# A change to a kernel

A Trainium2 kernel in raw Bass. Each change is traced through the code before it is run; then its result is given, and at the end why.

## The inputs

From the reference program:

~~~python
kernel_name = 'mk_adaln_d1_jaxref_r8_ad3f20'
_drawn_inputs = setup_inputs
def setup_inputs(seed: int=0):
    np.random.seed(seed)
    _w = jnp.asarray
    def _L0_attn_setup():
        import jax, jax.numpy as jnp
        import numpy as np
        NUM_HEADS = 16
        LN_EPS = 1e-05
        key = jax.random.key(seed)
        ks = jax.random.split(key, 5)
        B, S, E = (4, 128, 128)
        x = jax.random.normal(ks[0], (B, S, E), dtype=jnp.float32)
        Wq = jax.random.normal(ks[1], (E, E), dtype=jnp.float32) * E ** (-0.5)
        Wk = jax.random.normal(ks[2], (E, E), dtype=jnp.float32) * E ** (-0.5)
        Wv = jax.random.normal(ks[3], (E, E), dtype=jnp.float32) * E ** (-0.5)
        Wo = jax.random.normal(ks[4], (E, E), dtype=jnp.float32) * E ** (-0.5)
        gamma = jnp.ones((E,), dtype=jnp.float32)
        beta = jnp.zeros((E,), dtype=jnp.float32)
        return {'x': x, 'Wq': Wq, 'Wk': Wk, 'Wv': Wv, 'Wo': Wo, 'gamma': gamma, 'beta': beta}
    _L0_attn_in = _L0_attn_setup()
    def _L0_ffn_setup():
        import jax, jax.numpy as jnp
        import numpy as np
        E, K = (8, 2)
        key = jax.random.key(seed)
        ks = jax.random.split(key, 5)
        B, S, H, I = (2, 128, 128, 512)
        scale_h = 1.0 / np.sqrt(H)
        scale_i = 1.0 / np.sqrt(I)
        return {'hidden_states': jax.random.normal(ks[0], (B, S, H), jnp.float32), 'conf_w': jax.random.normal(ks[1], (E, H), jnp.float32) * 0.1 * scale_h, 'conf_b': jnp.zeros((E,), jnp.float32), 'gate_w': jax.random.normal(ks[2], (E, I, H), jnp.float32) * scale_h, 'up_w': jax.random.normal(ks[3], (E, I, H), jnp.float32) * scale_h, 'down_w': jax.random.normal(ks[4], (E, H, I), jnp.float32) * scale_i, 'wealth': jnp.ones((E,), jnp.float32)}
    _L0_ffn_in = _L0_ffn_setup()
    _L0_c = _w((lambda *s: np.random.randn(*s).astype(np.float32) * 0.05)(8, 128))
    _L0_wmod = _w((lambda *s: np.random.randn(*s).astype(np.float32) * 0.05)(128, 6 * 128) * 128 ** (-0.5))
    _d = {'L0_attn_x': _L0_attn_in['x'], 'L0_attn_Wq': _L0_attn_in['Wq'], 'L0_attn_Wk': _L0_attn_in['Wk'], 'L0_attn_Wv': _L0_attn_in['Wv'], 'L0_attn_Wo': _L0_attn_in['Wo'], 'L0_attn_gamma': _L0_attn_in['gamma'], 'L0_attn_beta': _L0_attn_in['beta'], 'L0_ffn_conf_w': _L0_ffn_in['conf_w'], 'L0_ffn_conf_b': _L0_ffn_in['conf_b'], 'L0_ffn_gate_w': _L0_ffn_in['gate_w'], 'L0_ffn_up_w': _L0_ffn_in['up_w'], 'L0_ffn_down_w': _L0_ffn_in['down_w'], 'L0_ffn_wealth': _L0_ffn_in['wealth'], 'L0_c': _L0_c, 'L0_wmod': _L0_wmod}
    _x0 = _d['L0_attn_x']
    _d['L0_attn_x'] = jax.random.normal(jax.random.fold_in(jax.random.key(seed), 1), (8, 512, 128), dtype=_x0.dtype)
    del _x0
    return _d
def setup_inputs(seed=0):
    import zlib
    import numpy as np
    out = dict(_drawn_inputs(seed))
    spreads = {'L0_attn_gamma': (1.0, 0.2),
     'L0_attn_beta': (0.0, 0.33),
     'L0_ffn_conf_b': (0.0, 0.1),
     'L0_ffn_wealth': (1.0, 0.2)}
    factors = {}
    for name, (base, spread) in spreads.items():
        noise = np.random.default_rng([zlib.crc32(name.encode()), seed]).standard_normal(out[name].shape)
        drawn = base * np.exp(spread * noise) if base else spread * noise
        out[name] = jnp.asarray(drawn.astype(out[name].dtype))
    for name, factor in factors.items():
        out[name] = (out[name] * factor).astype(out[name].dtype)
    return out
~~~

## The kernel

This version passes the check below. Parts that the changes do not touch are left out, as marked.

~~~python
from contextlib import ExitStack
import concourse.bass as bass
from concourse import mybir
ALU = mybir.AluOpType
ACT = mybir.ActivationFunctionType
AX = mybir.AxisListType
F32 = mybir.dt.float32
BF16 = mybir.dt.bfloat16
I32 = mybir.dt.int32
P = 128
B = 8
S = 512
E = 128
H = 16
D = E // H
TB = S // P
G = 4
J = H // G
NT = B * TB
# ... lines 20 to 24 left out
STEPS = B * G
# ... lines 26 to 29 left out
UNITS = 10
NBANKS, TBANKS = 4, 2
CHUNKS = (0, 1, 3, 2)
NX = 8
FF = 512
FC = FF // P
REGION = B * S + P
ROW = 132
TOK = B * S
FTILES = (2 * TOK) // P + NX - 1
PAIR = 2 * TB
YROWS = 2 * TOK + 2 * NX * P + TB
XROWS = NX * REGION + NX * P
U = 6
# ... lines 44 to 49 stand in the diff
        return [(0, k, 3, 512)]
    if k < 8:
# ... lines 52 to 65 left out
def adaln_attention_moe(nc, x, cT, wmod, wqT, wkT, wvT, woT, gamma, beta,
# ... lines 67 to 69 left out
    xd = nc.dram_tensor("dispatched", [XROWS, ROW], F32, kind="Internal").ap()
    yd = nc.dram_tensor("expert_out", [YROWS, E], F32, kind="Internal").ap()
    with ExitStack() as ctx:
        def sb(name, shape, dt=F32):
            return ctx.enter_context(nc.sbuf_tensor(name, shape, dt))
        sems = {}
        def sem(name):
            sems[name] = ctx.enter_context(nc.semaphore(name))
            return sems[name]
        psN = ctx.enter_context(nc.psum_tensor("psN", [P, NBANKS, 512], F32))
        psT = ctx.enter_context(nc.psum_tensor("psT", [P, TBANKS, 512], F32))
        psO = ctx.enter_context(nc.psum_tensor("psO", [P, 512], F32))
        psM = ctx.enter_context(nc.psum_tensor("psM", [P, 512], F32))
        xall = sb("xall", [P, B, TB, E])
# ... lines 84 to 88 left out
        vaug = sb("vaug", [P, TB, H, 32])
# ... lines 90 to 97 left out
        on = sb("on", [P, TB, E])
        onn = sb("onn", [P, TB, E])
        lnT = sb("lnT", [P, S])
        proj = sb("proj", [P, TB, E])
# ... lines 102 to 110 left out
        stO = sb("stO", [P, TB, 6])
        mvO = sb("mvO", [P, TB, 2])
# ... lines 113 to 125 left out
        modbc = sb("modbc", [P, B, 4, E])
# ... lines 127 to 138 left out
        ones = sb("ones", [P, P])
        before_t = sb("before_t", [P, P])
        padtok = sb("padtok", [P, 2 * NX], I32)
# ... lines 142 to 145 left out
        rows = sb("rows", [P, TB, ROW])
        xn2 = sb("xn2", [P, TB, E])
        h2T = sb("h2T", [P, S])
        st2 = sb("st2", [P, TB, 6])
        mv2 = sb("mv2", [P, TB, 2])
        vare2 = sb("vare2", [P, TB])
        rstd2 = sb("rstd2", [P, TB])
        en = sb("en", [P, TB, NX])
        bids, masked_b, t2, t3, first, second, both = (
            sb(n, [P, TB, NX]) for n in ("bids", "masked_b", "t2", "t3", "first", "second", "both"))
        taken = sb("taken", [P, TB + 1, NX])
# ... lines 157 to 161 left out
        base = sb("base", [P, NX])
# ... lines 163 to 165 left out
        thr = sb("thr", [P, NT])
        jv_i = sb("jv_i", [P, FTILES], I32)
        jv = sb("jv", [P, FTILES])
        part_i = sb("part_i", [P, 1], I32)
        part = sb("part", [P, 1])
        ntile = sb("ntile", [P, NX])
# ... lines 172 to 177 stand in the diff
        dsc = [sb(f"dsc{i}", [P, 4]) for i in range(U)]
        dest = [sb(f"dest{i}", [P, 1], I32) for i in range(U)]
        ew_in, fc_in = sem("ew_in"), sem("fc_in")
        f_zero, f_const, f_chain = sem("f_zero"), sem("f_const"), sem("f_chain")
        sr_chain, rsr_chain, rsr_ready, xr_ready = sem("sr_chain"), sem("rsr_chain"), sem("rsr_ready"), sem("xr_ready")
        h2_chain, h2_ready, h2T_full, h2T_ready = sem("h2_chain"), sem("h2_ready"), sem("h2T_full"), sem("h2T_ready")
        z_full, z_ready = sem("z_full"), sem("z_ready")
# ... lines 185 to 190 stand in the diff
        xgT_full, xgT_ready, ew_ready, g_full, u_full, sg_ready, hh_ready = (
            sem("xgT_full"), sem("xgT_ready"), sem("ew_ready"), sem("g_full"), sem("u_full"), sem("sg_ready"),
            sem("hh_ready"))
        y_full, dsc_chain, y_ready = sem("y_full"), sem("dsc_chain"), sem("y_ready")
        y_out = [sem(f"y_out{i}") for i in range(U)]
        yp_in = [sem(f"yp_in{i}") for i in range(B)]
        second_ready, c2_chain, fin_ready = sem("second_ready"), sem("c2_chain"), sem("fin_ready")
        fin_out = sem("fin_out")
        c_in, wm_in, w_in = sem("c_in"), sem("wm_in"), sem("w_in")
        x_in = [sem(f"x_in{b}") for b in range(B)]
        zeroed, ident_ready, consts_ready, vaug_set = sem("zeroed"), sem("ident_ready"), sem("consts_ready"), sem("vaug_set")
        c_exp, c_silu, c_chain = sem("c_exp"), sem("c_silu"), sem("c_chain")
        modT_full, modT_ready, mod8_full, mod8_chain, mod8_ready = (
            sem("modT_full"), sem("modT_ready"), sem("mod8_full"), sem("mod8_chain"), sem("mod8_ready"))
# ... lines 205 to 215 left out
        m_in = [sem(f"m_in{g}") for g in range(G)]
        t_full, exp_done, masked = sem("t_full"), sem("exp_done"), sem("masked")
        pv_done, oT_ready, og_full, og_rec, og_done = (
            sem("pv_done"), sem("oT_ready"), sem("og_full"), sem("og_rec"), sem("og_done"))
        so_chain, rso_chain, rso_ready, onn_ready = sem("so_chain"), sem("rso_chain"), sem("rso_ready"), sem("onn_ready")
        lnT_full, lnT_ready, wo_full, proj_ready, x1_ready = (
            sem("lnT_full"), sem("lnT_ready"), sem("wo_full"), sem("proj_ready"), sem("x1_ready"))
        out_done = sem("out_done")
        banks = [psN[:, i] for i in range(NBANKS)] + [psT[:, i] for i in range(TBANKS)]
        psG, psU, psX = banks[0:2], banks[2:4], banks[5][:, 0:P]
        psY = psO[:, 0:E]
        psF = banks[0:4]
        abs8, clamp8, sign8 = (probs[0:B, 1, i * 4 * E:(i + 1) * 4 * E].rearrange("p (i e) -> p i e", i=4)
# ... lines 229 to 235 stand in the diff
        space_q = [qst_all[:].rearrange("p g j s -> p (g j s)").bitcast(F32), 0]
        def carve(space, *shape):
# ... lines 238 to 245 left out
            return v.rearrange("p (" + " ".join(names) + ") -> p " + " ".join(names),
                               **dict(zip(names, shape)))
# ... lines 248 to 262 stand in the diff
              for b in range(B)]
        def slots_of(b):
            return slots_last if isinstance(b, int) and b == B - 1 else slots
        passed = {e: sem(f"passed_{e}") for e in ("sp", "pe", "dve", "pool")}
        def hold(name, eng, s, value):
            eng.wait_ge(s, value)
            if not isinstance(value, int):
                eng.sem_inc(passed[name], 1)
        def step_at(b, g, n):
            return b + (g + n) // G, (g + n) % G
        def has_earlier(b):
            return not (isinstance(b, int) and b == 0)
# ... lines 275 to 292 left out
        def _(sp):
# ... lines 294 to 325 left out
            def step(b, g):
# ... lines 327 to 336 left out
                if isinstance(b, int) and 1 <= G * b + g <= 6:
                    for i in (2 * (G * b + g - 1), 2 * (G * b + g - 1) + 1):
                        dst, src = ((gu_w[:, :, 0], gateT), (gu_w[:, :, 1], upT), (down_w, downT))[i // 4]
                        e = slice(i % 4 * (NX // 4), (i % 4 + 1) * (NX // 4))
                        sp.dma_start(dst[:, e], src[:, e]).then_inc(ew_in, 16)
# ... lines 342 to 344 left out
            for g in range(G):
                sp.wait_ge(consts_ready, g + 1)
# ... lines 347 to 349 left out
            def tile_in(i, u):
                j = U * i + u
                if not (isinstance(i, int) and i == 0):
                    hold("sp", sp, xgT_full, j - U + 1)
# ... lines 354 to 372 stand in the diff
                tile_in(TURNS - 1, u)
            pairs_in(sp, 0)
            for b in range(B):
                sp.wait_ge(fin_ready, b + 1)
                sp.dma_start(out[b].rearrange("(n p) e -> p n e", p=P), xall[:, b]).then_inc(fin_out, 16)
            sp.wait_ge(fin_out, 16 * B)
        @block.tensor
        def _(pe):
            bank = [None]
            def take(free=None):
                if bank[0] is not None:
                    pe.wait_ge(*bank[0])
                bank[0] = free
# ... lines 386 to 407 left out
            def values(b, g, c):
# ... lines 409 to 415 left out
                base, stride, _ = probs_block(blk)
# ... lines 417 to 422 left out
            def turn_values(b, g):
                take((og_done, 4 * b + g + 1))
                pe.wait_ge(oT_ready, 4 * b + g + 1)
                for n in range(TB):
                    mm = pe.transpose(psM[:, n * P:(n + 1) * P], oT[:, n * P:(n + 1) * P], identf[:])
                mm.then_inc(og_full, 1)
# ... lines 429 to 450 left out
            def turn_attn(b):
                take((lnT_ready, b + 1))
                pe.wait_ge(onn_ready, b + 1)
                for n in range(TB):
                    mm = pe.transpose(psM[:, n * P:(n + 1) * P], onn[:, n, :], identf[:])
                mm.then_inc(lnT_full, 1)
            def project_o(b):
                take((proj_ready, b + 1))
                for n in range(TB):
                    mm = pe.matmul(psM[:, n * P:(n + 1) * P], lnT[:, n * P:(n + 1) * P], wo[:], start=True, stop=True)
                mm.then_inc(wo_full, 1)
# ... lines 462 to 464 left out
            def turn_h(b):
                if h_bank(b) is psM:
                    take((h2T_ready, b + 1))
                pe.wait_ge(h2_ready, b + 1)
                for n in range(TB):
                    mm = pe.transpose(h_bank(b)[:, n * P:(n + 1) * P], rows_of(b)[:, n, 0:E], identf[:])
                mm.then_inc(h2T_full, 1)
            def experts(b):
# ... lines 473 to 482 left out
            def rank(b):
                if h_bank(b) is psM:
                    take((r_chain, LINKS * b + 21))
                else:
                    pe.wait_ge(z_ready, b + 1)
                pe.wait_ge(taken_chain, 5 * b + 6)
# ... lines 489 to 494 stand in the diff
                        nat(*step_at(b, g, 2), k)
                    if k < UNITS:
                        scores(b, g, k)
                    if k == 1 and g == 2 and has_batch(b - 2):
                        rank(b - 2)
# ... lines 500 to 525 left out
                        if g == 1 and k == 6:
                            project_v(b + 1)
# ... lines 528 to 533 stand in the diff
            for i in range(2):
                mm = pe.matmul(psM[:, i * B:(i + 1) * B], wm[:, i * E:(i + 1) * E], csil[:], start=True, stop=True)
            mm.then_inc(modT_full, 1)
            take((mod8_chain, 1))
            pe.matmul(psM[0:B, :], csil[:], wm[:, 2 * E:6 * E], start=True, stop=True).then_inc(mod8_full, 1)
# ... lines 539 to 560 left out
            all_steps(step)
            L = B - 1
# ... lines 563 to 579 stand in the diff
                if not (isinstance(i, int) and j == 0):
                    pe.wait_ge(xgT_ready, j)
                pe.transpose(psX, xg[u][:, 0:E], identf[:]).then_inc(xgT_full, 1)
            def gate_up(i, u):
                j, par = U * i + u, u % 2
# ... lines 585 to 593 left out
            def down(i, u):
# ... lines 595 to 597 left out
                if not (isinstance(i, int) and j == 0):
                    pe.wait_ge(y_ready, j)
                for c in range(FC):
                    mm = pe.matmul(psY, hh[par][:, c * P:(c + 1) * P], down_w[:, bass.ds(e, 1), c, :],
                                   start=(c == 0), stop=(c == FC - 1))
# ... lines 603 to 619 stand in the diff
        @block.scalar
        def _(act):
            act.wait_ge(c_in, 16)
            nc.scalar.activation(cse[:], cs[:], ACT.Exp, scale=-1.0).then_inc(c_exp, 1)
            def h_norm(b, tiles=range(TB)):
                if 0 in tiles:
                    act.wait_ge(rsr_ready, b + 1)
                    if has_earlier(b):
                        act.wait_ge(h2_ready, b)
# ... lines 629 to 643 left out
            def o_norm(b, tiles=range(TB)):
# ... lines 645 to 692 left out
            def keep_attn(b):
                act.wait_ge(lnT_full, b + 1)
                nc.scalar.activation(lnT[:], psM[:], ACT.Identity, scale=gam[:, 0:1], bias=bet[:, 0:1]
                                     ).then_inc(lnT_ready, 1)
# ... lines 697 to 699 left out
            def keep_h(b):
                act.wait_ge(h2T_full, b + 1)
                if has_earlier(b):
                    act.wait_ge(z_full, b)
                nc.scalar.activation(h2T[:], h_bank(b)[:], ACT.Copy).then_inc(h2T_ready, 1)
            def keep_z(b):
                act.wait_ge(z_full, b + 1)
                if has_earlier(b):
                    act.wait_ge(r_chain, LINKS * (b - 1) + 1 if isinstance(b, int) else LINKS * b)
                nc.scalar.activation(en[:].rearrange("p n e -> p (n e)"), h_bank(b)[:, 0:TB * NX], ACT.Exp, scale=-1.0
                                     ).then_inc(z_ready, 1)
            def exp_bids(b):
                act.wait_ge(r_chain, LINKS * b + 16)
                nc.scalar.activation(edbid[:], dbid[:], ACT.Exp).then_inc(ed_ready, 1)
# ... lines 714 to 757 left out
            for b in range(EARLY):
                keep_spread(b, psT[:, b % TBANKS])
            keep_max(0, 0)
            shift_in(1)
            high(1, q_full, qparts, q_hi)
# ... lines 763 to 776 stand in the diff
                if not (isinstance(i, int) and j < 2):
                    act.wait_ge(u_full, j - 1)
                nc.scalar.activation(ew[par][:].rearrange("p k f -> p (k f)"),
                                     gu_w[:, bass.ds(e, 1)].rearrange("p o k f -> p (o k f)"), ACT.Copy).then_inc(ew_ready, 1)
            def silu(i, u):
                j, par = U * i + u, u % 2
                act.wait_ge(g_full, j + 1)
                if not (isinstance(i, int) and j < 2):
                    act.wait_ge(hh_ready, j - 1)
                nc.scalar.activation(sg[par], psG[par], ACT.Silu).then_inc(sg_ready, 1)
            def at(i, u):
                return i + u // U, u % U
            def turn(i, last=False):
                for u in range(LAST if last else U):
                    if not (last and u == LAST - 1):
                        keep_weights(*at(i, u + 1))
                    silu(i, u)
# ... lines 794 to 802 stand in the diff
            for b in range(B):
                act.wait_ge(yp_in[b], 16)
# ... lines 805 to 809 left out
        def _(dve):
# ... lines 811 to 819 left out
            def stats(src, s6, chain, tiles):
                for n in tiles:
                    V.bn_stats(s6[:, n, :], src[:, n, :]).then_inc(chain, 1)
            def mean_var(s6, m2, chain, b, used):
                if used is not None and has_earlier(b):
                    hold("dve", dve, used, b)
                hold("dve", dve, chain, 8 * b + 4)
                for n in range(TB):
                    V.bn_aggr(m2[:, n, :], s6[:, n, :]).then_inc(chain, 1)
            def norm(src, m2, rs, dst, done, tiles):
                for n in tiles:
                    last = V.tensor_scalar(dst[:, n, :], src[:, n, :], m2(n), rs(n), ALU.subtract, ALU.mult)
                if TB - 1 in tiles:
                    last.then_inc(done, 1)
# ... lines 834 to 870 left out
            def normalise(b, g):
# ... lines 872 to 880 left out
            def gate_out(b):
                dve.wait_ge(wo_full, b + 1)
                if not (isinstance(b, int) and b == 0):
                    dve.wait_ge(x1_ready, b)
                nc.vector.tensor_tensor(proj[:], psM[:].rearrange("p (n e) -> p n e", n=TB),
                                        modbc[:, b, 0:1, :].broadcast_to([P, TB, E]), ALU.mult).then_inc(proj_ready, 1)
            def h_stats(b, tiles):
                hold("dve", dve, x1_ready, b + 1)
                stats(xall[:, b], st2, sr_chain, tiles)
            def over(ap, shape):
                return ap.unsqueeze(2).broadcast_to(shape)
            grid = [P, TB, NX]
            def route(b, i):
# ... lines 894 to 963 left out
            def step(b, g):
                for k in range(NAT):
# ... lines 966 to 1012 left out
                    if has_batch(b - 1):
                        if g == 1:
                            if k == 2:
                                hold("dve", dve, og_done, 4 * b)
                                stats(on, stO, so_chain, (0, 1))
                            if k == 3:
                                stats(on, stO, so_chain, (2, 3))
                            if k == 4:
# ... lines 1021 to 1031 stand in the diff
            nc.vector.tensor_copy(modT[:, 0, :], psM[:, 0:B]).then_inc(modT_ready, 1)
            dve.wait_ge(mod8_full, 1)
            nc.vector.tensor_copy(mod8[:].rearrange("p i e -> p (i e)"), psM[0:B, :]).then_inc(mod8_chain, 1)
# ... lines 1035 to 1051 left out
            for i in (0, 3):
                nc.vector.scalar_tensor_tensor(out=mod8[:, i, :], in0=sign8[:, i, :], scalar=-1.0, in1=clamp8[:, i, :],
                                               op0=ALU.add, op1=ALU.mult).then_inc(mod8_chain, 1)
            nc.vector.tensor_scalar_add(mod8[:, 2, :], mod8[:, 2, :], 1.0).then_inc(mod8_chain, 1)
            dve.wait_ge(mod8_chain, 10)
            nc.vector.nop().then_inc(mod8_ready, 1)
# ... lines 1058 to 1060 left out
            for dst, src in ((pri, pri_i), (base, base_i), (thr, thr_i), (jv, jv_i), (part, part_i), (tok, tok_i)):
                link(V.tensor_copy(dst[:], src[:]))
# ... lines 1063 to 1068 stand in the diff
            for k in range(NAT):
                maxima(0, 0, k)
# ... lines 1071 to 1078 left out
            residue(1, q_hi, qparts, qres, q_r1, q_parts)
            middle(1, qres, qparts, q_r1, q_mid)
# ... lines 1081 to 1136 stand in the diff
                if not (isinstance(i, int) and j < 2):
                    dve.wait_ge(u_full, j - 1)
                V.tensor_copy(xgT[par], psX).then_inc(xgT_ready, 1)
            def multiply(i, u):
                j, par = U * i + u, u % 2
                dve.wait_ge(sg_ready, j + 1)
                dve.wait_ge(u_full, j + 1)
                if not (isinstance(i, int) and j < 2):
                    dve.wait_ge(y_full, j - 1)
                V.tensor_tensor(hh[par], sg[par], psU[par], ALU.mult).then_inc(hh_ready, 1)
            def weights(i, u):
# ... lines 1148 to 1154 left out
                V.scalar_tensor_tensor(out=d[:, 0:1], in0=m[:, C_E0:C_E0 + 1], scalar=e, in1=m[:, C_W0:C_W0 + 1],
                                       op0=ALU.is_equal, op1=ALU.mult).then_inc(dsc_chain, 1)
                V.scalar_tensor_tensor(out=d[:, 1:2], in0=m[:, C_E0:C_E0 + 1], scalar=e, in1=m[:, C_W1:C_W1 + 1],
                                       op0=ALU.not_equal, op1=ALU.mult).then_inc(dsc_chain, 1)
                V.tensor_scalar(d[:, 2:3], m[:, C_E0:C_E0 + 1], e, float(TB), ALU.not_equal, ALU.mult).then_inc(dsc_chain, 1)
                dve.wait_ge(dsc_chain, 5 * j + 3)
                V.tensor_tensor(d[:, 3:4], d[:, 0:1], d[:, 1:2], ALU.add).then_inc(dsc_chain, 1)
                V.tensor_tensor(dest[u][:], d[:, 2:3], m[:, C_TOK:C_TOK + 1], ALU.add).then_inc(dsc_chain, 1)
            def weigh(i, u):
                j = U * i + u
                dve.wait_ge(y_full, j + 1)
                dve.wait_ge(dsc_chain, 5 * j + 5)
# ... lines 1167 to 1183 stand in the diff
            for b in range(B):
                dve.wait_ge(second_ready, b + 1)
                total = psF[b % len(psF)].rearrange("p (n e) -> p n e", n=TB)
                V.tensor_tensor(total, total, yp[b][:, 0], ALU.add).then_inc(c2_chain, 1)
# ... lines 1188 to 1191 left out
        def _(pool):
# ... lines 1193 to 1226 left out
            def o_inv(b):
                inv_shift(mvO, vareO, rstdO, shiftO, so_chain, onn_ready, rso_chain, rso_ready, b)
            def h_inv(b):
                inv_shift(mv2, vare2, rstd2, shift2, sr_chain, xr_ready, rsr_chain, rsr_ready, b)
            def low(b, res, parts, mid, done):
                hold("pool", pool, mid, b + 1)
                gp.tensor_tensor(parts[:, 2, :], res[:], parts[:, 1, :], ALU.subtract).then_inc(done, 1)
            def mask(b, g, c):
                base, stride, units = probs_block(CHUNKS[c])
# ... lines 1236 to 1239 left out
            def add_attn(b):
                hold("pool", pool, proj_ready, b + 1)
                gp.tensor_tensor(xall[:, b], xall[:, b], proj[:], ALU.add).then_inc(x1_ready, 1)
            def h_scale(b):
                hold("pool", pool, xr_ready, b + 1)
                gp.tensor_tensor(xn2[:], xn2[:], modbc[:, b, 2:3, :].broadcast_to([P, TB, E]), ALU.mult).then_inc(h2_chain, 1)
            def h_shift(b):
                hold("pool", pool, h2_chain, b + 1)
                if has_earlier(b):
                    hold("pool", pool, dispatched, 16 * 2 * TB * b)
                gp.tensor_tensor(rows_of(b)[:, :, 0:E], xn2[:], modbc[:, b, 1:2, :].broadcast_to([P, TB, E]), ALU.add).then_inc(h2_ready, 1)
            def count(b):
# ... lines 1252 to 1257 stand in the diff
                    hold("pool", pool, taken_chain, 5 * b + 2 + n)
                    gp.tensor_tensor(taken[:, n + 1], taken[:, n], both[:, n], ALU.add).then_inc(taken_chain, 1)
            def scatter(b, tiles):
                hold("pool", pool, r_chain, LINKS * (b + 1))
                for n in tiles:
                    for k in range(2):
                        gp.indirect_dma_start(xd[:, :], bass.IndirectOffsetOnAxis(ap=slots_of(b)[:, k, n:n + 1], axis=0),
                                              rows_of(b)[:, n, :], None).then_inc(dispatched, 16)
# ... lines 1266 to 1311 left out
            gp.iota(padtok[:], pattern=[[P, 2 * NX]], base=2 * TOK, channel_multiplier=1).then_inc(f_const, 1)
            low(0, qres, qparts, q_mid, q_parts)
            low(0, kres, kparts, k_mid, k_parts)
# ... lines 1315 to 1335 stand in the diff
                send(TURNS - 1, u)
            for b in range(B):
                pool.wait_ge(c2_chain, 2 * b + 2)
                gp.tensor_tensor(xall[:, b], xall[:, b], yp[b][:, 0], ALU.add).then_inc(fin_ready, 1)
# ... lines 1340 to 1372 left out
~~~

## The check

Each version is built for the chip and then run in the instruction-level simulator with its race detector on. The run must end, and the outputs must be finite and agree with the reference within bounds. A version can fail by a data race, a semaphore race, a deadlock, NaN or inf, wrong values, a read of memory that it has not written, or a refusal by the build. The simulator fills memory that was never written with NaN and refuses most reads of bytes that still belong to an earlier tile.

## Change 1, to the kernel above

~~~diff
--- before.py
+++ after.py
@@ -44,6 +44,11 @@
 TURNS = -(-FTILES // U)
 LAST = FTILES - U * (TURNS - 1)
 LINKS = 27
+HEAD = 5
+FULL_B = 5
+N1 = U * HEAD
+N2 = FTILES - N1
+assert N1 * P <= 2 * S * FULL_B - NX * (P - 1)
 C_TOK, C_E0, C_W0, C_W1 = 128, 129, 130, 131
 def nat_blocks(k):
     if k < 4:
@@ -172,6 +177,12 @@
         cums = [sb(f"cums{i}", [P, 4 + NX]) for i in range(2)]
         counts = sb("counts", [P, NX])
         padslots = sb("padslots", [P, NX], I32)
+        full_base = sb("full_base", [P, NX])
+        nfull = sb("nfull", [P, NX])
+        nhead = sb("nhead", [P, NX + 1])
+        passed_by = sb("passed_by", [P, N2 * NX])
+        tile_used = sb("tile_used", [P, N2])
+        tile_row = sb("tile_row", [P, N2])
         tile_e = sb("tile_e", [P, FTILES])
         tile_row_i = sb("tile_row_i", [P, FTILES], I32)
         tile_w_i = sb("tile_w_i", [P, FTILES], I32)
@@ -185,6 +196,7 @@
         taken_chain = sem("taken_chain")
         r_chain, ed_ready, slot_full, count_full = (
             sem("r_chain"), sem("ed_ready"), sem("slot_full"), sem("count_full"))
+        head_counted = sem("head_counted")
         dispatch_ready, tiles_ready, dispatched, pads_out = (
             sem("dispatch_ready"), sem("tiles_ready"), sem("dispatched"), sem("pads_out"))
         xg_in = [sem(f"xg_in{i}") for i in range(U)]
@@ -229,7 +241,6 @@
                                for i in range(3))
         wm = probs[:, 0, 0:6 * E]
         rowsel = down_w[0:B, NX - 2:NX].rearrange("p e c f -> p (e c f)").rearrange("p (b t) -> p b t", b=B)
-        space_v = [vaug[:].rearrange("p n h c -> p (n h c)"), 0]
         space_p = [probs[:, 1, :], 0]
         space_w = [probs[:, 0, :], 0]
         space_k = [kst_all[:].rearrange("p g j s -> p (g j s)").bitcast(F32), 0]
@@ -248,15 +259,13 @@
         sg, hh = ([carve(space_p, FF) for _ in range(2)] for _ in range(2))
         ew = [carve(space_w, 2, FF) for _ in range(2)]
         xgT = [carve(space_p, P) for _ in range(2)]
-        passed_by, passed_n = (carve(space_p, FTILES, NX) for _ in range(2))
-        over_thr = carve(space_v, NX, NT)
-        tile_used, tile_row = (carve(space_v, FTILES) for _ in range(2))
+        over_thr = passed_by[:, 0:NX * NT].rearrange("p (e i) -> p e i", e=NX)
         xg = [carve(space_k, ROW) for _ in range(U)]
         ysb = [carve(space_k, E) for _ in range(U)]
         padrows = carve(space_q, 2 * NX, ROW)
         rows_last = carve(space_k, TB, ROW)
         def h_bank(b):
-            return psN[:, 0] if isinstance(b, int) and b == B - 2 else psM
+            return psT[:, 0] if isinstance(b, int) and b == B - 2 else psM
         def rows_of(b):
             return rows_last if isinstance(b, int) and b == B - 1 else rows
         yp = [probs[:, b // 4, b % 4 * 2 * TB * E:(b % 4 + 1) * 2 * TB * E].rearrange("p (k n e) -> p k n e", k=2, n=TB)
@@ -354,19 +363,26 @@
                     hold("sp", sp, dsc_chain, 5 * (j - U + 1))
                 row = sp.value_load(tile_row_i[0:1, bass.ds(j, 1)], min_val=0, max_val=XROWS - P)
                 sp.dma_start(xg[u], xd[bass.ds(row, P), :]).then_inc(xg_in[u], 16)
-            sp.wait_ge(dispatch_ready, 1)
-            sp.dma_start(xd[NX * REGION:XROWS, :].rearrange("(n p) c -> p n c", p=P), padrows[:, NX:, :]
-                         ).then_inc(pads_out, 16)
-            sp.wait_ge(dispatch_ready, 2)
-            for e in range(NX):
+            def pads_out_of(e):
+                if e == 0:
+                    sp.wait_ge(dispatch_ready, 1)
+                    sp.dma_start(xd[NX * REGION:XROWS, :].rearrange("(n p) c -> p n c", p=P), padrows[:, NX:, :]
+                                 ).then_inc(pads_out, 16)
+                    sp.wait_ge(dispatch_ready, 2)
                 row = sp.value_load(padslots[0:1, e:e + 1], min_val=0, max_val=XROWS - P)
                 sp.dma_start(xd[bass.ds(row, P), :], padrows[:, e, :]).then_inc(pads_out, 16)
+            sp.wait_ge(dispatched, 16 * 2 * TB * FULL_B)
+            sp.wait_ge(t_full, UNITS * (STEPS - 2))
+            sp.wait_ge(tiles_ready, 1)
+            for j in range(N1):
+                tile_in(*divmod(j, U))
+                if N1 - 7 <= j < N1 - 3:
+                    pads_out_of(2 * (j - N1 + 7))
+                    pads_out_of(2 * (j - N1 + 7) + 1)
             sp.wait_ge(pads_out, 16 * (1 + NX))
-            sp.wait_ge(tiles_ready, 1)
+            sp.wait_ge(tiles_ready, 2)
             sp.wait_ge(dispatched, 16 * 2 * NT)
-            for u in range(U):
-                tile_in(0, u)
-            with sp.Fori(1, TURNS - 1) as i:
+            with sp.Fori(HEAD, TURNS - 1) as i:
                 for u in range(U):
                     tile_in(i, u)
             for u in range(LAST):
@@ -489,6 +505,14 @@
                 pe.matmul(h_bank(b)[:, 0:TB * NX], before_t[:], both[:].rearrange("p n e -> p (n e)"), start=True, stop=False)
                 pe.matmul(h_bank(b)[:, 0:TB * NX], ones[:], taken[:, 0:TB].rearrange("p n e -> p (n e)"),
                           start=False, stop=True).then_inc(slot_full, 1)
+            def count_head():
+                take((head_counted, 1))
+                pe.wait_ge(taken_chain, 5 * FULL_B + 1)
+                pe.matmul(psM[:, 0:NX], ones[:], taken[:, TB], start=True, stop=True).then_inc(count_full, 1)
+            def count_all():
+                take()
+                pe.wait_ge(taken_chain, 5 * B + 1)
+                pe.matmul(psM[:, 0:NX], ones[:], taken[:, TB], start=True, stop=True).then_inc(count_full, 1)
             def step(b, g):
                 for k in range(NAT):
                     if there(b, g, 2):
@@ -528,6 +552,8 @@
                     if has_batch(b - 1):
                         if g == 2 and k == 7:
                             project_o(b - 1)
+                    if (b, g, k) == (B - 1, 0, 6):
+                        count_head()
             pe.wait_ge(wm_in, 16)
             pe.wait_ge(c_silu, 1)
             take((modT_ready, 1))
@@ -563,17 +589,25 @@
             turn_values(L, 2)
             for c in range(1, TB):
                 values(L, 3, c)
-            turn_values(L, 3)
-            turn_attn(L)
-            turn_h(L - 1)
-            project_o(L)
-            experts(L - 1)
-            turn_h(L)
-            rank(L - 1)
-            experts(L)
-            rank(L)
-            take()
-            pe.matmul(psM[:, 0:NX], ones[:], taken[:, TB], start=True, stop=True).then_inc(count_full, 1)
+            def between(j):
+                if j == 0:
+                    turn_values(L, 3)
+                if j == 3:
+                    turn_attn(L)
+                    turn_h(L - 1)
+                if j == 4:
+                    project_o(L)
+                if j == 5:
+                    experts(L - 1)
+                if j == 9:
+                    turn_h(L)
+                if j == 10:
+                    rank(L - 1)
+                    experts(L)
+                if j == 15:
+                    rank(L)
+                if j == 17:
+                    count_all()
             def turn_in(i, u):
                 j, par = U * i + u, u % 2
                 pe.wait_ge(xg_in[u], 16 * (i + 1))
@@ -603,17 +637,23 @@
                 mm.then_inc(y_full, 1)
             def at(i, u):
                 return i + u // U, u % U
-            def turn(i, first=False, last=False):
+            def turn(i, last=False):
                 for u in range(LAST if last else U):
                     if not (last and u == LAST - 1):
                         turn_in(*at(i, u + 1))
                     gate_up(i, u)
-                    if not (first and u < 1):
-                        down(*at(i, u - 1))
+                    down(*at(i, u - 1))
             pe.wait_ge(tiles_ready, 1)
+            pe.wait_ge(exp_done, UNITS * STEPS)
             turn_in(0, 0)
-            turn(0, first=True)
-            with pe.Fori(1, TURNS - 1) as i:
+            for j in range(N1):
+                turn_in(*divmod(j + 1, U))
+                gate_up(*divmod(j, U))
+                between(j)
+                if j > 0:
+                    down(*divmod(j - 1, U))
+            pe.wait_ge(tiles_ready, 2)
+            with pe.Fori(HEAD, TURNS - 1) as i:
                 turn(i)
             turn(TURNS - 1, last=True)
             down(TURNS - 1, LAST - 1)
@@ -763,14 +803,24 @@
             all_steps(step)
             h_norm(B - 2, (2, 3))
             keep_values(B - 1, 3)
-            o_norm(B - 1)
-            keep_attn(B - 1)
-            keep_h(B - 2)
-            keep_z(B - 2)
-            exp_bids(B - 2)
-            keep_h(B - 1)
-            keep_z(B - 1)
-            exp_bids(B - 1)
+            L = B - 1
+            def between(j):
+                if j == 2:
+                    o_norm(L)
+                if j == 3:
+                    keep_attn(L)
+                    keep_h(L - 1)
+                if j == 6:
+                    keep_z(L - 1)
+                if j == 7:
+                    h_norm(L)
+                if j == 9:
+                    keep_h(L)
+                if j == 10:
+                    exp_bids(L - 1)
+                    keep_z(L)
+                if j == 14:
+                    exp_bids(L)
             def keep_weights(i, u):
                 j, par = U * i + u, u % 2
                 e = act.value_load(tile_w_i[0:1, bass.ds(j, 1)], min_val=0, max_val=NX - 1)
@@ -794,9 +844,15 @@
             nc.scalar.preload_act_table(ACT.Silu)
             act.wait_ge(ew_in, 16 * 12)
             act.wait_ge(tiles_ready, 1)
+            act.wait_ge(pv_done, TB * (STEPS - 1))
             keep_weights(0, 0)
-            turn(0)
-            with act.Fori(1, TURNS - 1) as i:
+            for j in range(N1):
+                if j == N1 - 1:
+                    act.wait_ge(tiles_ready, 2)
+                keep_weights(*divmod(j + 1, U))
+                silu(*divmod(j, U))
+                between(j)
+            with act.Fori(HEAD, TURNS - 1) as i:
                 turn(i)
             turn(TURNS - 1, last=True)
             pairs_in(act, 1)
@@ -1021,11 +1077,62 @@
                                 mean_var(stO, mvO, so_chain, b - 1, onn_ready)
                         if g == 2 and k == 8:
                             gate_out(b - 1)
+                    if (b, g, k) == (B - 1, 0, 7):
+                        dve.wait_ge(count_full, 1)
+                        V.tensor_tensor(counts[:], psM[:, 0:NX], full_base[:], ALU.subtract).then_inc(head_counted, 1)
+                    if (b, g, k) == (B - 1, 2, 4):
+                        dve.wait_ge(head_counted, 1)
+                        tiles_of(nfull)
+                        running(nfull)
+                    if (b, g, k) == (B - 1, 2, 6):
+                        head_shares()
+                    if (b, g, k) == (B - 1, 2, 9):
+                        table(slice(0, N1), nfull, None)
+                        V.nop().then_inc(tiles_ready, 1)
+                    if (b, g, k) == (B - 1, 3, 6):
+                        dve.wait_ge(t_full, UNITS * (STEPS - 1))
+                        link(V.memset(padrows[:, :, 0:C_E0], 0.0))
+                        link(V.memset(padrows[:, :, C_E0], -1.0))
+                        link(V.memset(padrows[:, :, C_W0:], 0.0))
+                        V.tensor_copy(padrows[:, :, C_TOK], padtok[:]).then_inc(dispatch_ready, 1)
             links = [0]
             def link(ins):
                 ins.then_inc(f_chain, 1)
                 links[0] += 1
                 dve.wait_ge(f_chain, links[0])
+            def tiles_of(n):
+                link(V.tensor_tensor(over_thr, over(counts[:], [P, NX, NT]), thr[:].unsqueeze(1).broadcast_to([P, NX, NT]),
+                                     ALU.is_gt))
+                link(V.tensor_reduce(n[:], over_thr, axis=AX.X, op=ALU.add))
+            def running(n):
+                link(V.tensor_copy(cums[0][:, 4:], n[:, 0:NX]))
+                a, c = cums
+                for sh in (1, 2, 4):
+                    link(V.tensor_tensor(c[:, 4:], a[:, 4:], a[:, 4 - sh:4 + NX - sh], ALU.add))
+                    a, c = c, a
+            def head_shares():
+                own = nhead[:, 0:NX]
+                link(V.tensor_tensor(own, nfull[:], cums[1][:, 4:], ALU.subtract))
+                link(V.tensor_scalar(own, own, float(N1), 0.0, ALU.add, ALU.max))
+                link(V.tensor_tensor(own, own, nfull[:], ALU.min))
+            def table(js, n, first):
+                w = js.stop - js.start
+                wide = [P, w, NX]
+                v = passed_by[:, 0:w * NX].rearrange("p (j e) -> p j e", e=NX)
+                used, row = tile_used[:, 0:w], tile_row[:, 0:w]
+                link(V.tensor_tensor(v, over(jv[:, 0:w], wide), cums[1][:, 4:].unsqueeze(1).broadcast_to(wide), ALU.is_ge))
+                link(V.tensor_reduce(tile_e[:, js], v, axis=AX.X, op=ALU.add))
+                link(V.tensor_tensor(v, v, n[:].unsqueeze(1).broadcast_to(wide), ALU.mult))
+                link(V.tensor_reduce(used, v, axis=AX.X, op=ALU.add))
+                if first is None:
+                    link(V.tensor_tensor(used, jv[:, 0:w], used, ALU.subtract))
+                else:
+                    link(V.scalar_tensor_tensor(out=used, in0=jv[:, 0:w], scalar=first, in1=used, op0=ALU.add,
+                                                op1=ALU.subtract))
+                link(V.tensor_scalar(row, tile_e[:, js], float(REGION), None, ALU.mult))
+                link(V.scalar_tensor_tensor(out=tile_row_i[:, js], in0=used, scalar=float(P), in1=row,
+                                            op0=ALU.mult, op1=ALU.add))
+                link(V.tensor_scalar(tile_w_i[:, js], tile_e[:, js], float(NX - 1), None, ALU.min))
             x_stats(0)
             dve.wait_ge(modT_full, 1)
             nc.vector.tensor_scalar_add(modT[:, 1, :], psM[:, B:2 * B], 1.0).then_inc(c_chain, 1)
@@ -1063,6 +1170,10 @@
             link(V.tensor_scalar(part0[:], part[:], 0.0, None, ALU.is_equal))
             link(V.tensor_scalar(taken[:, TB], base[:], part0[:, 0:1], None, ALU.mult))
             V.nop().then_inc(taken_chain, 1)
+            link(V.tensor_scalar_add(full_base[:], base[:], float(P) - 0.5))
+            link(V.memset(cums[0][:, 0:4], 0.0))
+            link(V.memset(cums[1][:, 0:4], 0.0))
+            link(V.memset(nhead[:, NX:], 0.0))
             dve.wait_ge(fc_in, 48)
             for b in range(1, 4):
                 x_stats(b)
@@ -1081,56 +1192,57 @@
             all_steps(step)
             L = B - 1
             normalise(L, 2)
-            normalise(L, 3)
-            hold("dve", dve, og_done, 4 * B)
-            stats(on, stO, so_chain, range(TB))
-            mean_var(stO, mvO, so_chain, L, onn_ready)
-            gate_out(L)
-            dve.wait_ge(proj_ready, B)
-            V.tensor_tensor(xall[:, L], xall[:, L], proj[:], ALU.add).then_inc(x1_ready, 1)
-            h_stats(L, range(TB))
-            mean_var(st2, mv2, sr_chain, L, rsr_ready)
-            for i in range(8):
-                route(L - 1, i)
-            dve.wait_ge(rsr_chain, 3 * B)
-            norm(xall[:, L], lambda n: mv2[:, n, 0:1], lambda n: rstd2[:, n:n + 1], xn2, xr_ready, range(TB))
-            dve.wait_ge(xr_ready, B)
-            V.tensor_tensor(xn2[:], xn2[:], modbc[:, L, 2:3, :].broadcast_to([P, TB, E]), ALU.mult).then_inc(h2_chain, 1)
-            dve.wait_ge(h2_chain, B)
-            V.tensor_tensor(rows_of(L)[:, :, 0:E], xn2[:], modbc[:, L, 1:2, :].broadcast_to([P, TB, E]), ALU.add).then_inc(h2_ready, 1)
-            for i in range(8, LINKS):
-                route(L - 1, i)
-            link(V.memset(padrows[:, :, 0:C_E0], 0.0))
-            link(V.memset(padrows[:, :, C_E0], -1.0))
-            link(V.memset(padrows[:, :, C_W0:], 0.0))
-            V.tensor_copy(padrows[:, :, C_TOK], padtok[:]).then_inc(dispatch_ready, 1)
-            for i in range(LINKS):
-                route(L, i)
-            dve.wait_ge(count_full, 1)
-            link(V.tensor_copy(padslots[:], psM[:, 0:NX]))
-            V.nop().then_inc(dispatch_ready, 1)
-            link(V.tensor_tensor(counts[:], psM[:, 0:NX], base[:], ALU.subtract))
-            link(V.tensor_tensor(over_thr, over(counts[:], [P, NX, NT]), thr[:].unsqueeze(1).broadcast_to([P, NX, NT]),
-                                 ALU.is_gt))
-            link(V.tensor_reduce(ntile[:], over_thr, axis=AX.X, op=ALU.add))
-            link(V.memset(cums[0][:, 0:4], 0.0))
-            link(V.memset(cums[1][:, 0:4], 0.0))
-            link(V.tensor_copy(cums[0][:, 4:], ntile[:]))
-            a, c = cums
-            for sh in (1, 2, 4):
-                link(V.tensor_tensor(c[:, 4:], a[:, 4:], a[:, 4 - sh:4 + NX - sh], ALU.add))
-                a, c = c, a
-            wide = [P, FTILES, NX]
-            link(V.tensor_tensor(passed_by, over(jv[:], wide), a[:, 4:].unsqueeze(1).broadcast_to(wide), ALU.is_ge))
-            link(V.tensor_reduce(tile_e[:], passed_by, axis=AX.X, op=ALU.add))
-            link(V.tensor_tensor(passed_n, passed_by, ntile[:].unsqueeze(1).broadcast_to(wide), ALU.mult))
-            link(V.tensor_reduce(tile_used, passed_n, axis=AX.X, op=ALU.add))
-            link(V.tensor_tensor(tile_used, jv[:], tile_used, ALU.subtract))
-            link(V.tensor_scalar(tile_row, tile_e[:], float(REGION), None, ALU.mult))
-            link(V.scalar_tensor_tensor(out=tile_row_i[:], in0=tile_used, scalar=float(P), in1=tile_row,
-                                        op0=ALU.mult, op1=ALU.add))
-            link(V.tensor_scalar(tile_w_i[:], tile_e[:], float(NX - 1), None, ALU.min))
-            V.nop().then_inc(tiles_ready, 1)
+            def ahead(j):
+                if j == 5:
+                    gate_out(L)
+                    dve.wait_ge(proj_ready, B)
+                    V.tensor_tensor(xall[:, L], xall[:, L], proj[:], ALU.add).then_inc(x1_ready, 1)
+                if j == 6:
+                    h_stats(L, range(TB))
+                    mean_var(st2, mv2, sr_chain, L, rsr_ready)
+                if j == 7:
+                    for i in range(5):
+                        route(L - 1, i)
+                if j == 8:
+                    for i in range(5, 10):
+                        route(L - 1, i)
+                if j == 9:
+                    for i in range(10, 16):
+                        route(L - 1, i)
+                if j == 11:
+                    for i in range(16, LINKS):
+                        route(L - 1, i)
+                if j == 12:
+                    for i in range(5):
+                        route(L, i)
+                if j == 13:
+                    for i in range(5, 10):
+                        route(L, i)
+                if j == 14:
+                    for i in range(10, 16):
+                        route(L, i)
+                if j == 16:
+                    for i in range(16, LINKS):
+                        route(L, i)
+                if j == 18:
+                    dve.wait_ge(count_full, 2)
+                    link(V.tensor_copy(padslots[:], psM[:, 0:NX]))
+                    V.nop().then_inc(dispatch_ready, 1)
+                    link(V.tensor_tensor(counts[:], psM[:, 0:NX], base[:], ALU.subtract))
+                    tiles_of(ntile)
+                if j == 19:
+                    link(V.tensor_tensor(nfull[:], ntile[:], nhead[:, 0:NX], ALU.subtract))
+                    running(nfull)
+                    link(V.tensor_tensor(nfull[:], ntile[:], nhead[:, 1:], ALU.subtract))
+                if j == 20:
+                    table(slice(N1, FTILES), nfull, nhead[:, 0:1])
+                    V.nop().then_inc(tiles_ready, 1)
+            def behind(j):
+                if j == 0:
+                    normalise(L, 3)
+                    dve.wait_ge(og_done, 4 * B)
+                    stats(on, stO, so_chain, range(TB))
+                    mean_var(stO, mvO, so_chain, L, onn_ready)
             def keep_tile(i, u):
                 j, par = U * i + u, u % 2
                 dve.wait_ge(xgT_full, j + 1)
@@ -1167,17 +1279,23 @@
                 V.tensor_scalar(ysb[u], psY, dsc[u][:, 3:4], None, ALU.mult).then_inc(y_ready, 1)
             def at(i, u):
                 return i + u // U, u % U
-            def turn(i, first=False, last=False):
+            def turn(i, last=False):
                 for u in range(LAST if last else U):
                     if not (last and u == LAST - 1):
                         keep_tile(*at(i, u + 1))
                     multiply(i, u)
-                    if not (first and u < 1):
-                        weigh(*at(i, u - 1))
+                    weigh(*at(i, u - 1))
                     weights(i, u)
             keep_tile(0, 0)
-            turn(0, first=True)
-            with dve.Fori(1, TURNS - 1) as i:
+            for j in range(N1):
+                keep_tile(*divmod(j + 1, U))
+                ahead(j)
+                multiply(*divmod(j, U))
+                behind(j)
+                if j > 0:
+                    weigh(*divmod(j - 1, U))
+                weights(*divmod(j, U))
+            with dve.Fori(HEAD, TURNS - 1) as i:
                 turn(i)
             turn(TURNS - 1, last=True)
             weigh(TURNS - 1, LAST - 1)
@@ -1252,6 +1370,8 @@
                 if has_earlier(b):
                     hold("pool", pool, slot_full, b)
                 hold("pool", pool, taken_chain, 5 * b + 1)
+                if b == FULL_B:
+                    pool.wait_ge(count_full, 1)
                 gp.tensor_copy(taken[:, 0], taken[:, TB]).then_inc(taken_chain, 1)
                 hold("pool", pool, r_chain, LINKS * b + 15)
                 for n in range(TB):
@@ -1315,21 +1435,38 @@
             x_inv(slice(1, 2), 2)
             low(1, qres, qparts, q_mid, q_parts)
             all_steps(step)
-            scatter(B - 3, (2, 3))
-            o_inv(B - 1)
-            h_scale(B - 2)
-            h_shift(B - 2)
-            h_inv(B - 1)
-            count(B - 2)
-            scatter(B - 2, (0, 1, 2))
-            count(B - 1)
-            scatter(B - 2, (3,))
-            scatter(B - 1, range(TB))
+            L = B - 1
+            scatter(L - 2, (2, 3))
+            h_scale(L - 1)
+            o_inv(L)
+            h_shift(L - 1)
+            def ahead(j):
+                if j == 5:
+                    h_inv(L)
+                if j == 6:
+                    h_scale(L)
+                    h_shift(L)
+                if j == 8:
+                    count(L - 1)
+                if j == 10:
+                    scatter(L - 1, (0,))
+                if j == 11:
+                    scatter(L - 1, (1,))
+                if j == 12:
+                    scatter(L - 1, (2,))
+                if j == 13:
+                    count(L)
+                    scatter(L - 1, (3,))
+                if 16 <= j < 16 + TB:
+                    scatter(L, (j - 16,))
             def send(i, u):
                 hold("pool", pool, y_ready, U * i + u + 1)
                 gp.indirect_dma_start(yd[:, :], bass.IndirectOffsetOnAxis(ap=dest[u][:, 0:1], axis=0),
                                       ysb[u], None).then_inc(y_out[u], 16)
-            with pool.Fori(0, TURNS - 1) as i:
+            for j in range(N1):
+                ahead(j)
+                send(*divmod(j, U))
+            with pool.Fori(HEAD, TURNS - 1) as i:
                 for u in range(U):
                     send(i, u)
             for u in range(LAST):
~~~

### Trace

1. The hunks in order.
   - Constants: HEAD, FULL_B, N1, N2 and an assert.
   - SBUF: new full_base, nfull, nhead, passed_by, tile_used, tile_row. Semaphore head_counted. `over_thr` becomes a view of passed_by, and space_v goes.
   - PSUM: `h_bank(B-2)` moves from psN[:, 0] to psT[:, 0].
   - SP: head tiles 0..29 start after `dispatched` 640, `t_full` 300 and tiles_ready 1. Pads go out at j = 23..26. The tail waits tiles_ready 2 and dispatched 1024.
   - PE: count_head, count_all, and `between(j)` inside the head loop.
   - ACT: `between(j)`, with `h_norm(L)` new at j = 7.
   - DVE: table helpers, table work in step B-1, `ahead` and `behind`. The final xn2 norm, scale and shift leave DVE.
   - Pool: a count_full wait in count(5). `h_scale(L)` and `h_shift(L)` join pool's `ahead(6)`, and scatters spread over j = 10..19.

2. Constants. FTILES = 64 + 7 = 71, TURNS = 12, LAST = 5, N1 = 30, N2 = 41. The assert reads 3840 <= 5120 - 1016 = 4104, so it holds.

3. Does the head table name only full tiles? counts = c - 127.5, and `is_gt` against thresholds, if they are 0, 128, ..., counts floor(c/128): c = 128 gives 0.5 > 0, one tile; c = 127 gives none. The thr_i fill is left out. `running` writes cums[1], cums[0], cums[1], so its result is in cums[1], which `head_shares` and `table` read. The share is min(nfull, max(0, 30 - exclusive sum)). Sound.

4. Does the tail index agree? The wanted local tile is j' - sum over k<e of (ntile_k - nhead_k) + nhead_e. The code subtracts the sum of ntile_k - nhead_{k+1} and adds nhead_0, which is the same number. Column NX of nhead is set to 0 before use. At least 64 tiles exist, 34 of them in the tail, so at most 7 tail entries fall in the empty region, inside XROWS. Views: over_thr needs 256 columns, tail passed_by 328, and the buffer has 328.

5. Can `dispatched` 640 be met by a mix of batches 4 and 5? `h_shift(5)` itself holds `dispatched` at 16*2*4*5 = 640 before scatter(5) can be issued, so 640 is reached by batches 0..4 alone. The Trainium skill's DMA page warns that two DMAs in flight on one semaphore can blur a count; this hold prevents that here. Later scatters write slots at or above the counts of five batches, outside the full head tiles.

6. count_head: it waits taken_chain 26 = 1 + 5*5. count(5) waits count_full 1 before touching taken, so no increment passes it. The next psM user waits head_counted 1, and DVE supplies that at (7, 0, 7). Closed.

7. psT[:, 0] for batch 6: psX is banks[5] = psT[:, 1], a different bank. PE waits exp_done 320 before the head, covering the ACT reads of scores. Closed.

8. Early head, by engine order. PE j=0 turns values(L, 3); DVE `behind(0)` normalises and makes so_chain 64. Pool has `scatter(L - 2, (2, 3))`, `h_scale(6)`, `o_inv(7)` (released by so_chain), `h_shift(6)`. That last one holds `dispatched` at 16*8*6 = 768: batches 0..5 are all issued by then, so it passes. ACT j=2 runs o_norm. PE and ACT j=3, PE j=4 and DVE j=5 follow in turn. Nothing sticks so far.

9. Pool `ahead(5)`: h_inv(7) wants sr_chain 64 from DVE `ahead(6)`. DVE reaches j=6 needing no send beyond those already issued, as ysb[5] and dest[5] are on first use. Pool then issues send(5).

10. Pool `ahead(6)`: `h_scale(7)` wants xr_ready 8, from ACT `h_norm(L)` at j=7. ACT reaches 7 because PE needs only y_ready 6 and xgT_ready 8 there, and DVE is not yet blocked on y_out. The scale runs and h2_chain reaches 8.

11. Does `h_shift(7)` pass? The lines are
   `if has_earlier(b): hold("pool", pool, dispatched, 16 * 2 * TB * b)`.
   has_earlier(7) is true, since only an integer 0 makes it false. The value is 16*2*4*7 = 896, all eight DMAs of each of batches 0..6. Before this change the last shift was a DVE instruction, which carried only `dve.wait_ge(h2_chain, B)`; rows_last needs no reuse wait. The helper is unchanged by the diff.

12. Who brings `dispatched` from 768 to 896? The printed incrementer is `scatter`. scatter(6) is issued in pool `ahead(10)`, `(11)`, `(12)` and `(13)`. The step loop does not issue it: the old epilogue had all four tiles of batch B-2 after the loop, and the diff moves those. Pads increment pads_out and sends increment y_out. So 768 is the most the semaphore can show while pool stands in `ahead(6)`, and its own later instructions hold the missing 128.

13. Could another engine free pool? No: scatter is pool work behind the wait in the same instruction stream. The rest stops in turn. DVE weights(12) reuses dest[0], which needs send(6), and send(6) sits behind the shift. PE turn_h(7) at j=9 wants h2_ready 8, which that shift would make. ACT keep_h(7) then waits for h2T_full. The other streams block.

14. Remaining places, briefly. Pads after tile 23 need dispatch_ready 2 from DVE `ahead(18)`, which needs tiles only to 19. ACT waits tiles_ready 2 before weights of tile 30. xg uses 792 floats of kst_all under the t_full 300 wait; the owner of that part in steps 30 and 31 is in lines left out. ew in probs[:, 0] waits pv_done 124, through step 30. SBUF growth is about 1.7 KiB and the total cannot be formed.

15. Weighing. The table arithmetic and the head's row separation hold. The pool wait for 896 stands ahead of the only DMAs that can supply it, on every schedule. The kst_all question is only possible. The forecast is a hang, with pool stopped in `h_shift(B - 1)`.

Verdict before the run: it deadlocks (chance of passing: 4 in 100).

### Result

The version deadlocked.

~~~text
DeadlockException: Deadlock detected!
simulate(): machine quiescent with 14 timeline(s) still parked — deadlock:
  Core 0: PL waits for an instruction of its own.
  The program has branches, so an instruction said to be still to come may never run.
  Core 0: PL is stuck at I-12747 (TensorTensor, kernel.py:1368): dispatched (Sem123) is 768 and must be >= 896. PL I-12779 (DMACopy, kernel.py:1384) would add 16, but comes 17 instructions after this wait, on the same engine; 15 more instructions would add to it.
  Core 0: PE is stuck at I-5251 (Matmult, kernel.py:486): h2_ready (Sem110) is 7 and must be >= 8. PL I-12747 (TensorTensor, kernel.py:1368) would add 1, but PL is stuck at it.
  Core 0: SP is stuck at I-581 (TensorLoad, kernel.py:364): dsc_chain (Sem139) is 45 and must be >= 50. DVE I-11169 (TensorScalarPtr, kernel.py:1267) would add 1, but comes 3 instructions after I-11165, where DVE is stuck; 159 more instructions would add to it.
  Core 0: ACT is stuck at I-8457 (EventSemaphore, just before kernel.py:744): h2T_full (Sem111) is 7 
~~~

## Trying a fix

Steps 11 and 12 found it: PL waits at `h_shift(B - 1)` for `dispatched` 896 and has 768, with scatter(6) later in its stream. PE, SP and ACT follow from that. The hold guards `rows`; batch 7 writes `rows_last`, so only that batch must skip it.

~~~diff
--- before.py
+++ after.py
@@ -1364,5 +1364,5 @@
             def h_shift(b):
                 hold("pool", pool, h2_chain, b + 1)
-                if has_earlier(b):
+                if has_earlier(b) and rows_of(b) is rows:
                     hold("pool", pool, dispatched, 16 * 2 * TB * b)
                 gp.tensor_tensor(rows_of(b)[:, :, 0:E], xn2[:], modbc[:, b, 1:2, :].broadcast_to([P, TB, E]), ALU.add).then_inc(h2_ready, 1)
~~~

Pool now makes h2_ready 8, so PE passes `turn_h(L)` and pool reaches scatter(6). The write to `rows_last` follows send(5), whose y_ready 6 comes after PE's last scores, so the kst_all bytes are free. Batches 1 to 6 keep their hold. The later count, route and scatter waits appear to close. Left-out route lines, and a race in the part not yet run, remain the risk. Chance of passing: 75 in 100.

The patched version passed the check.

The run confirms that the patched version ends, without a reported race and with outputs in bounds; it was not run on a chip. The patch cures the fault: batch 7 skips a hold that guards another buffer, and no part of the change is given up. "so the kst_all bytes are free" is a guess in part: send(5) orders the write after PE's scores, but other uses of those bytes may lie in left-out lines.

## Why change 1 failed

The deciding rule comes from the code and the message: an in-order stream cannot pass a wait that only its own later instructions can meet. Before the change pool called `h_shift` only up to B-2, whose threshold was met by scatters already issued. A chip would hang too, as the Trainium skill's page on debugging hangs describes for unsatisfiable semaphore waits.

The trace in hindsight. The forecast was right, and by the real cause, in steps 11 and 12.

Step 13 gives DVE's stop as "DVE weights(12) reuses dest[0], which needs send(6)". DVE never gets there. `dsc_chain` is 45 = 5·9, so weights 0 to 8 ran. DVE most likely waits in `weigh(8)` for `y_full` 9, since PE stops in `between(9)` before `down(8)`.

Step 10 says "PE needs only y_ready 6". That list is not complete: `turn_in(8)` also waits for `xg_in[2]` at 32, and the waits inside `gate_up` are left out. ACT needs PE to reach `gate_up(7)`, and the last `down` before it is `down(5)`, which needs y_ready 5; y_ready 6 is for `down(6)`, which comes after it.

Step 14's kst_all doubt rests on left-out lines. The patched version passed with that layout, which settles it for the simulator only. Step 3 rests on the unseen `thr` fill.

To carry over. When a helper that waits on a running count is called for a further batch or moved earlier, compute its threshold for that batch and check that no increment it needs comes only later in the same engine's stream, or from another engine that is itself held until this wait has passed. Check also whether the buffer it now writes needs that wait at all.
